# A change to a kernel

A Trainium2 kernel in raw Bass. Each change is traced through the code before it is run; then its result is given, and at the end why.

## The inputs

From the reference program:

~~~python
kernel_name = 'mk_macaron_d1_jaxref_r4_484ca6'
~~~

The reference program's inputs, by name, type and shape:

~~~text
L0_attn_x: float32 [32, 512, 256]
L0_attn_Wq: float32 [256, 256]
L0_attn_Wk: float32 [256, 256]
L0_attn_Wv: float32 [256, 256]
L0_attn_Wf: float32 [256, 256]
L0_attn_g_norm_w: float32 [64]
L0_attn_Wo: float32 [256, 256]
L0_ffn_m1: float32 [256, 64]
L0_ffn_m2: float32 [64, 16, 64]
L0_ffn_mb: float32 [16, 64]
L0_ffn_w1: float32 [256, 16, 64]
L0_ffn_w2: float32 [64, 16, 256]
L0_ffn_b2: float32 [256]
~~~

## The kernel

This version passes the check below. Parts that the changes do not touch are left out, as marked.

~~~python
from contextlib import ExitStack
import concourse.bass as bass
from concourse import mybir
P = 128
class Tile:
    def __init__(self, n0, base, tiles, i=None, unroll=2):
        self.n = n0 if i is None else i * unroll + n0
        self.row = self.n - base
        self.slot = n0 % 2
        self.half = n0 // 2 if i is None else i * (unroll // 2) + n0 // 2
        self.ring = n0 % 4
        self.chunk = (n0 - base) % 4
        self.seq = (n0 - base) // 4 if i is None else i * (unroll // 4) + (n0 - base) // 4
        self.last = base + tiles
    def has(self, lag):
        return not isinstance(self.n, int) or 0 <= self.n - lag < self.last
def after(eng, sem, tile, lag=0):
    if tile.has(lag):
        eng.wait_ge(sem, tile.n + (1 - lag))
# ... lines 20 to 25 stand in the diff
    def step(s, i=None):
        for stage, offset in stages:
# ... lines 28 to 39 left out
def build(nc, a, out, tiles, d_model, d_ff, d2, d_low, heads):
    f32, f16 = mybir.dt.float32, mybir.dt.float16
# ... lines 42 to 44 left out
    KD = d_model // P
    KF = d_ff // P
    GROUPS = d_ff // d2
    BANK = 512
# ... lines 49 to 54 left out
    S_ATT = 64.0
    HD = d_model // heads
    PAIRS = d_model // P
    CHUNKS = 4
    GATE = 1.0 / 8.0
# ... lines 60 to 62 left out
    with ctx:
        def sb(name, shape, dt=f32):
            return ctx.enter_context(nc.sbuf_tensor(name, shape, dt))
        def sem(name):
# ... lines 67 to 72 stand in the diff
        w1_hl = sb("w1_hl", [P, 2, KD, d_ff], f16)
        w2_hl = sb("w2_hl", [P, 2, KF, d_model], f16)
        m1_hl = sb("m1_hl", [P, 2, KD, P], f16)
# ... lines 76 to 82 left out
        ident32 = sb("ident32", [P, P])
        wqkfv_hl = sb("wqkfv_hl", [P, 2, KD, 4 * d_model], f16)
        wo_hl = sb("wo_hl", [P, 2, KD, d_model], f16)
        ramp16 = sb("ramp16", [P, P], f16)
# ... lines 87 to 92 left out
        x_out = sb("x_out", [P, 2, d_model])
        stats = sb("stats", [P, 2, 6])
        moments = sb("moments", [P, 2, 2])
        var_eps = sb("var_eps", [P, 2, 1])
# ... lines 97 to 103 stand in the diff
        loaded = {n: sem(f"loaded_{n}") for n in names + ["b2", "wqkfv", "wo", "g"]}
        mb_rows_placed = sem("mb_rows_placed")
        ident_zeroed, ident_made = sem("ident_zeroed"), sem("ident_made")
        consts_set = sem("consts_set")
        highs_made, lows_made = sem("highs_made"), sem("lows_made")
        mb_chain = sem("mb_chain")
        masks_zeroed, masks_made, wo_scaled = sem("masks_zeroed"), sem("masks_made"), sem("wo_scaled")
        with ExitStack() as staging:
            def st(name, shape, dt=f32):
                return staging.enter_context(nc.sbuf_tensor(name, shape, dt))
# ... lines 114 to 252 left out
        class Norm:
# ... lines 254 to 260 left out
            def load(self, sp, t, src_t):
                after(sp, self.centred, t, lag=2)
                sp.dma_start(x_in[:, t.slot], src_t[t.row]).then_inc(self.loaded[t.slot], 16)
            def stats(self, dve, t):
                after(dve, self.centred, t, lag=2)
                after(dve, self.var_eps_made, t, lag=2)
                after_dma(dve, self.loaded, t)
                nc.vector.bn_stats(stats[:, t.slot], x_in[:, t.slot]).then_inc(self.stats_made, 1)
            def aggregate(self, dve, t):
                if isinstance(t.n, int):
                    after(dve, self.stats_made, t)
                nc.vector.bn_aggr(moments[:, t.slot], stats[:, t.slot]).then_inc(self.moments_made, 1)
# ... lines 273 to 282 left out
            def high(self, act, t):
                after(act, self.rstd_made, t)
                after(act, self.centred, t)
                after(act, self.xT_done, t, lag=2)
                nc.scalar.activation(xn_hl[:, t.slot, 0], xc[:, t.slot], ACT.Copy,
                                     scale=rstd[:, t.slot]).then_inc(self.high_made, 1)
            def low(self, dve, t):
                after(dve, self.high_made, t)
                nc.vector.scalar_tensor_tensor(xn_hl[:, t.slot, 1], xc[:, t.slot], rstd[:, t.slot],
                                               xn_hl[:, t.slot, 0], ALU.mult,
                                               ALU.subtract).then_inc(self.low_made, 1)
            def transpose(self, pe, t, xT_ps):
                after(pe, self.low_made, t)
                after(pe, self.xT_made, t, lag=1)
                for part in range(2):
                    for k in range(KD):
                        at = (part * KD + k) * P
                        last = nc.tensor.transpose(xT_ps[:, at:at + P],
                                                   xn_hl[:, t.slot, part, k * P:(k + 1) * P], ident16[:, :])
# ... lines 302 to 308 stand in the diff
                for lp, rp in ((0, 0), (0, 1), (1, 0)):
                    last = nc.tensor.matmul(dst, left(lp, k), right(rp, k), start=(k == 0 and lp == rp),
                                            stop=(k == blocks - 1 and lp == 1))
            return last
        def ffn_phase(src, dst, base):
            src_t = src.rearrange("(t p) d -> t p d", p=P)
            dst_t = dst.rearrange("(t p) d -> t p d", p=P)
            UNROLL, LONGEST_LAG = 8, 2
            scope = ExitStack()
            def fb(name, shape, dt=f32):
                return scope.enter_context(nc.sbuf_tensor(f"{name}_{base}", shape, dt))
# ... lines 320 to 331 left out
            with nc.Block() as block:
# ... lines 333 to 337 left out
                    def store(t):
                        after(sp, out_made, t)
                        sp.dma_start(dst_t[t.row], x_out[:, t.slot]).then_inc(out_stored[t.slot], 16)
# ... lines 341 to 344 left out
                def _(pool):
                    def add_bias(t):
                        after_dma(pool, res_loaded, t)
                        nc.gpsimd.tensor_tensor(x_res[:, t.slot], x_res[:, t.slot], half_b2[:, :],
                                                ALU.add).then_inc(res_biased, 1)
                    pipeline(pool, [(lambda t: norm.centre(pool, t), 3), (add_bias, -1)],
                             tiles, base, UNROLL, LONGEST_LAG)
# ... lines 352 to 367 left out
                    def evacuate_xT(t):
                        after(act, mid_done, t, lag=2)
                        norm.evacuate(act, t, xT_ps)
# ... lines 371 to 418 left out
                def _(pe):
                    def mask_logits(t):
# ... lines 421 to 429 left out
                        last.then_inc(logits_done, 1)
                    def transpose_hot(t):
                        after(pe, onehot_made, t)
                        after(pe, hotT_made, t, lag=1)
                        for c in range(KF):
                            last = nc.tensor.transpose(hotT_ps[:, c * P:(c + 1) * P],
                                                       onehot[:, t.slot, c * P:(c + 1) * P], ident16[:, :])
                        last.then_inc(hotT_done, 1)
                    def up(t):
                        after(pe, mid_high_made, t, lag=1)
                        after(pe, mid_low_made, t, lag=1)
# ... lines 441 to 453 stand in the diff
                        after(pe, out_made, t, lag=1)
                        three(res_ps[:, 0:d_model],
                              lambda p, k: midT_hl[:, t.slot, p, k], lambda p, k: w2_hl[:, p, k],
                              KF).then_inc(res_done, 1)
                    def transpose_x(t):
                        after(pe, low_h1_made, t, lag=1)
                        after(pe, low_low_made, t, lag=1)
                        norm.transpose(pe, t, xT_ps)
                    pipeline(pe, [(mask_logits, 0), (up, 0), (low_rank, 1), (down, -1), (transpose_hot, 0),
# ... lines 463 to 469 stand in the diff
            D = d_model
# ... lines 471 to 495 stand in the diff
            decay_own = fb("decay_own", [P, 2, D])
            decay_col = fb("decay_col", [P, 2, PAIRS])
            St = fb("St", [P, 4, D])
            StT = fb("StT", [P, 2, PAIRS, P])
            PtT = fb("PtT", [P, 2, PAIRS, P])
            A_masked = fb("A_masked", [P, 2, PAIRS, P])
            B_masked = fb("B_masked", [P, 2, PAIRS, P])
# ... lines 503 to 509 left out
            Hk = fb("Hk", [P, PAIRS, P])
            Hk_sum = fb("Hk_sum", [P, PAIRS, P])
            Hv = fb("Hv", [P, PAIRS, P])
# ... lines 513 to 516 left out
            o_sum_eps = fb("o_sum_eps", [P, 2, heads])
            o_rms = fb("o_rms", [P, 2, heads])
# ... lines 519 to 533 stand in the diff
                "o_done", "o_raw_made", "o_sq_made", "o_sum_made", "o_sum_eps_made", "o_rms_made",
                "o_norm_made", "o_high_made", "o_low_made", "oT_done", "oT_made",
# ... lines 536 to 538 left out
            def pairs_of(ap):
                return ap.rearrange("p (a c) -> p a c", a=PAIRS)
            def per_head(ap):
                return ap.rearrange("p (h a) -> p h a", a=1).broadcast_to([P, heads, HD])
            def after_chunk(eng, sem, t, counted, lag=0):
                chunk = (t.chunk - lag) % CHUNKS
                if chunk in counted and t.has(lag):
                    seq = t.seq + (t.chunk - lag) // CHUNKS
                    eng.wait_ge(sem, seq * len(counted) + chunk - counted[0] + 1)
            LATER = range(1, CHUNKS)
            EARLIER = range(0, CHUNKS - 1)
            with nc.Block() as block:
                @block.sync
                def _(sp):
                    def load_residual(t):
                        after(sp, S["att_res_added"], t, lag=2)
                        sp.dma_start(x_res[:, t.slot], src_t[t.row]).then_inc(res_loaded[t.slot], 16)
# ... lines 556 to 562 stand in the diff
                @block.gpsimd
# ... lines 564 to 576 stand in the diff
                            after(pool, S["L_done"], t, lag=2)
                            nc.gpsimd.tensor_tensor(
                                pairs_of(decay_own[:, t.slot]), pairs_of(decay_rows[:, t.slot]),
                                own_head[:, :].rearrange("p (a c) -> p a c", a=1).broadcast_to([P, PAIRS, P]),
                                ALU.mult).then_inc(S["decay_own_made"], 1)
                    def weight(t):
                        after(pool, S["prob_made"], t)
                        after(pool, S["PtT_done"], t, lag=2)
                        nc.gpsimd.tensor_tensor(Pt[:, t.slot], prob[:, t.slot], expG[:, t.ring],
                                                ALU.mult).then_inc(S["Pt_made"], 1)
                    def rms(t):
# ... lines 588 to 594 left out
                                                ALU.pow).then_inc(S["o_rms_made"], 1)
                        after(pool, S["o_rms_made"], t)
# ... lines 597 to 648 stand in the diff
                        nc.scalar.activation(StT[:, t.slot], pairs_of(bank_sT[:, 0:D]), ACT.Copy
                                             ).then_inc(S["StT_made"], 1)
                    def square(t):
                        after(act, S["o_raw_made"], t)
# ... lines 653 to 663 stand in the diff
                        nc.scalar.activation(o_hl[:, t.slot, 0], o_norm[:, t.slot], ACT.Copy
                                             ).then_inc(S["o_high_made"], 1)
                    def softmax_exp(t):
# ... lines 667 to 669 left out
                        nc.scalar.activation(prob[:, t.slot], centred_logit[:, t.slot], ACT.Exp, scale=QK_SCALE
                                             ).then_inc(S["prob_made"], 1)
# ... lines 672 to 729 stand in the diff
                            dst[:, :, :, :], by_pair4,
                            causal[:, :].rearrange("p (z a t) -> p z a t", z=1, a=1).broadcast_to([P, 2, PAIRS, P]),
                            ALU.mult).then_inc(made, 1)
                    def mask_B(t):
                        after(dve, S["o_done"], t, lag=1)
                        mask_heads(B_masked, t, S["B_done"], S["B_made"])
                    def mask_A(t):
# ... lines 737 to 745 left out
                    def sum_squares(t):
# ... lines 747 to 749 left out
                    def add_Hv(t):
# ... lines 751 to 757 stand in the diff
                        else:
                            nc.vector.tensor_copy(Hv_sum[:, :, :], update).then_inc(S["Hv_sum_made"], 1)
                    def decay_Hv(t):
# ... lines 761 to 805 left out
                    def o_low(t):
                        after(dve, S["o_high_made"], t)
                        nc.vector.tensor_tensor(o_hl[:, t.slot, 1], o_norm[:, t.slot], o_hl[:, t.slot, 0],
                                                ALU.subtract).then_inc(S["o_low_made"], 1)
                    def make_St(t):
# ... lines 811 to 816 left out
                    def finish(t):
# ... lines 818 to 838 stand in the diff
                        for a in range(PAIRS):
# ... lines 840 to 850 stand in the diff
                            for a in range(PAIRS):
                                last = nc.tensor.matmul(bank_pair[:, z * BANK + a * P:z * BANK + (a + 1) * P],
                                                        left(rows, a), right(rows, a), start=True, stop=True)
                        last.then_inc(done, 1)
                    def products_B(t):
                        after(pe, S["PtT_made"], t)
# ... lines 857 to 880 stand in the diff
                                last = nc.tensor.matmul(bank_rows[:, at:at + HD], inner[:, z, a],
                                                        right[:, at:at + HD], start=(t.chunk == 0),
                                                        stop=True,
                                                        skip_group_check=True)
# ... lines 885 to 896 stand in the diff
                        after_chunk(pe, S["Hk_sum_made"], t, EARLIER, lag=1)
                        for a in range(PAIRS):
                            last = nc.tensor.transpose(bank_sT[:, a * P:(a + 1) * P],
                                                       St[:, t.ring, a * P:(a + 1) * P], ident32[:, :])
# ... lines 901 to 950 stand in the diff
                                        last = nc.tensor.matmul(bank_16[:, a:a + 1],
                                                                gates[:, part, a * P:(a + 1) * P], ones[:, 0:1],
                                                                start=(n == 0 and part == 0),
                                                                stop=(n == 1 and part == 1))
# ... lines 955 to 971 stand in the diff
        res_loaded, out_stored = pair("res_loaded"), pair("out_stored")
        low_done, low_high_made = sem("low_done"), sem("low_high_made")
        low_h1_made, low_low_made = sem("low_h1_made"), sem("low_low_made")
        logits_done, runmax_made, step_made = sem("logits_done"), sem("runmax_made"), sem("step_made")
        onehot_made, mid_done = sem("onehot_made"), sem("mid_done")
        mid_high_made, mid_low_made, masked = sem("mid_high_made"), sem("mid_low_made"), sem("masked")
        hotT_done, hotT_made = sem("hotT_done"), sem("hotT_made")
        res_done, res_biased, out_made = sem("res_done"), sem("res_biased"), sem("out_made")
# ... lines 980 to 986 stand in the diff
    "g": "L0_attn_g_norm_w", "Wo": "L0_attn_Wo", "m1": "L0_ffn_m1", "m2": "L0_ffn_m2", "mb": "L0_ffn_mb",
# ... lines 988 to 1003 left out
    tokens, d_model = arrays["in_L0_attn_x"].shape
# ... lines 1005 to 1010 left out
~~~

## The check

Each version is built for the chip and then run in the instruction-level simulator with its race detector on. The run must end, and the outputs must be finite and agree with the reference within bounds. A version can fail by a data race, a semaphore race, a deadlock, NaN or inf, wrong values, a read of memory that it has not written, or a refusal by the build. The simulator fills memory that was never written with NaN and refuses most reads of bytes that still belong to an earlier tile.

## Change 1, to the kernel above

~~~diff
--- before.py
+++ after.py
@@ -20,6 +20,9 @@
 def after_dma(eng, sems, tile, lag=0):
     if tile.has(lag):
         eng.wait_ge(sems[tile.slot], tile.half * 16 + 16 * (1 - lag // 2))
+def after_ring_dma(eng, sems, tile, lag=0):
+    if tile.has(lag):
+        eng.wait_ge(sems[tile.ring], tile.seq * 16 + 16 * (1 - lag // 4))
 def pipeline(eng, stages, tiles, base, unroll, longest_lag):
     low = min(o for _, o in stages)
     high = max(o for _, o in stages)
@@ -67,6 +70,8 @@
             return ctx.enter_context(nc.semaphore(name))
         def pair(name):
             return [sem(f"{name}0"), sem(f"{name}1")]
+        def four(name):
+            return [sem(f"{name}{r}") for r in range(4)]
         def psum(scope, name, cols, dt=f32):
             return scope.enter_context(nc.psum_tensor(name, [P, cols], dt))
         ident16 = sb("ident16", [P, P], f16)
@@ -97,7 +102,7 @@
         rstd = sb("rstd", [P, 2, 1])
         xc = sb("xc", [P, 2, d_model])
         xn_hl = sb("xn_hl", [P, 2, 2, d_model], f16)
-        xT_hl = sb("xT_hl", [P, 2, 2, KD, P], f16)
+        xT_hl = sb("xT_hl", [P, 4, 2, KD, P], f16)
         step = sb("step", [P, 2, GROUPS, d2 + 2], f16)
         low_h1 = sb("low_h1", [P, 2, P], f16)
         names = ["w1", "w2", "m1", "m2", "mb"]
@@ -302,7 +307,7 @@
                 last.then_inc(self.xT_done, 1)
             def evacuate(self, act, t, xT_ps):
                 after(act, self.xT_done, t)
-                nc.scalar.activation(xT_hl[:, t.slot], xT_ps, ACT.Copy).then_inc(self.xT_made, 1)
+                nc.scalar.activation(xT_hl[:, t.ring], xT_ps, ACT.Copy).then_inc(self.xT_made, 1)
         def three(dst, left, right, blocks):
             last = None
             for k in range(blocks):
@@ -441,13 +446,13 @@
                         for c in range(KF):
                             cols = slice(c * P, (c + 1) * P)
                             last = three(mid_ps[:, cols], lambda p, k: w1_hl[:, p, k, cols],
-                                         lambda p, k: xT_hl[:, t.slot, p, k], KD)
+                                         lambda p, k: xT_hl[:, t.ring, p, k], KD)
                         last.then_inc(mid_done, 1)
                     def low_rank(t):
                         after(pe, norm.xT_made, t)
                         after(pe, low_low_made, t, lag=1)
                         after(pe, low_h1_made, t, lag=1)
-                        three(low_ps, lambda p, k: m1_hl[:, p, k], lambda p, k: xT_hl[:, t.slot, p, k],
+                        three(low_ps, lambda p, k: m1_hl[:, p, k], lambda p, k: xT_hl[:, t.ring, p, k],
                               KD).then_inc(low_done, 1)
                     def down(t):
                         after(pe, masked, t)
@@ -463,7 +468,79 @@
                                   (transpose_x, 2)],
                              tiles, base, UNROLL, LONGEST_LAG)
             scope.close()
-        def attention_phase(src, dst):
+        def project_phase(src, projected):
+            src_t = src.rearrange("(t p) d -> t p d", p=P)
+            base, UNROLL, LONGEST_LAG = 0, 4, 4
+            D = d_model
+            scope = ExitStack()
+            bank_qk = [psum(scope, f"project_qk{s}", BANK) for s in range(2)]
+            bank_fv = [psum(scope, f"project_fv{s}", BANK) for s in range(2)]
+            bank_xT = [psum(scope, f"project_xT{s}", BANK) for s in range(2)]
+            xT_ps = [b[:, :].bitcast(f16)[:, 0:2 * D] for b in bank_xT]
+            qkfv_out = scope.enter_context(nc.sbuf_tensor("qkfv_out", [P, 4, 4, D], f32))
+            norm = Norm("project")
+            qk_projected, fv_projected = sem("qk_projected"), sem("fv_projected")
+            swish_made, fv_scaled = sem("swish_made"), sem("fv_scaled")
+            qkfv_stored = four("qkfv_stored")
+            with nc.Block() as block:
+                @block.sync
+                def _(sp):
+                    def store(t):
+                        after(sp, swish_made, t)
+                        after(sp, fv_scaled, t)
+                        sp.dma_start(projected[t.row], qkfv_out[:, t.ring]).then_inc(qkfv_stored[t.ring], 16)
+                    pipeline(sp, [(lambda t: norm.load(sp, t, src_t), 6), (store, 0)],
+                             tiles, base, UNROLL, LONGEST_LAG)
+                    for r in range(4):
+                        sp.wait_ge(qkfv_stored[r], 16 * tiles // 4)
+                @block.gpsimd
+                def _(pool):
+                    pipeline(pool, [(lambda t: norm.centre(pool, t), 5)], tiles, base, UNROLL, LONGEST_LAG)
+                @block.vector
+                def _(dve):
+                    pipeline(dve, [(lambda t: norm.stats(dve, t), 5), (lambda t: norm.low(dve, t), 4),
+                                   (lambda t: norm.aggregate(dve, t), 5)],
+                             tiles, base, UNROLL, LONGEST_LAG)
+                @block.scalar
+                def _(act):
+                    nc.scalar.preload_act_table_set("silu_and_others")
+                    def evacuate_xT(t):
+                        after(act, fv_projected, t, lag=4)
+                        norm.evacuate(act, t, xT_ps[t.slot])
+                    def swish(t):
+                        after(act, qk_projected, t)
+                        after_ring_dma(act, qkfv_stored, t, lag=4)
+                        nc.scalar.activation(qkfv_out[:, t.ring, 0:2],
+                                             bank_qk[t.slot][:, :].rearrange("p (n d) -> p n d", n=2),
+                                             ACT.Silu, scale=1.0 / S_ATT).then_inc(swish_made, 1)
+                    def scale_fv(t):
+                        after(act, fv_projected, t)
+                        nc.scalar.activation(qkfv_out[:, t.ring, 2:4],
+                                             bank_fv[t.slot][:, :].rearrange("p (n d) -> p n d", n=2),
+                                             ACT.Copy, scale=1.0 / S_ATT).then_inc(fv_scaled, 1)
+                    pipeline(act, [(lambda t: norm.high(act, t), 4), (evacuate_xT, 2), (swish, 0), (scale_fv, 0)],
+                             tiles, base, UNROLL, LONGEST_LAG)
+                @block.tensor
+                def _(pe):
+                    def transpose_x(t):
+                        norm.transpose(pe, t, xT_ps[t.slot])
+                    def project_qk(t):
+                        after(pe, norm.xT_made, t)
+                        after(pe, swish_made, t, lag=2)
+                        for a in range(PAIRS):
+                            cols = slice(a * P, (a + 1) * P)
+                            three(bank_qk[t.slot][:, cols], lambda p, k: wqkfv_hl[:, p, k, cols],
+                                  lambda p, k: xT_hl[:, t.ring, p, k], KD)
+                        three(bank_qk[t.slot][:, D:2 * D], lambda p, k: xT_hl[:, t.ring, p, k],
+                              lambda p, k: wqkfv_hl[:, p, k, D:2 * D], KD).then_inc(qk_projected, 1)
+                    def project_fv(t):
+                        after(pe, fv_scaled, t, lag=2)
+                        three(bank_fv[t.slot][:, :], lambda p, k: xT_hl[:, t.ring, p, k],
+                              lambda p, k: wqkfv_hl[:, p, k, 2 * D:4 * D], KD).then_inc(fv_projected, 1)
+                    pipeline(pe, [(project_qk, 0), (transpose_x, 3), (project_fv, 0)],
+                             tiles, base, UNROLL, LONGEST_LAG)
+            scope.close()
+        def attention_phase(src, projected, dst):
             src_t = src.rearrange("(t p) d -> t p d", p=P)
             dst_t = dst.rearrange("(t p) d -> t p d", p=P)
             base, UNROLL, LONGEST_LAG = 0, 4, 4
@@ -471,25 +548,23 @@
             scope = ExitStack()
             def fb(name, shape, dt=f32):
                 return scope.enter_context(nc.sbuf_tensor(name, shape, dt))
-            bank_qk = psum(scope, "bank_qk", BANK)
-            bank_fv = psum(scope, "bank_fv", BANK)
+            bank_out = psum(scope, "bank_out", BANK)
+            bank_G = psum(scope, "bank_G", BANK)
             bank_16 = psum(scope, "bank_16", BANK)
-            bank_qkT = psum(scope, "bank_qkT", BANK)
+            bank_kT = psum(scope, "bank_kT", BANK)
             bank_pair = psum(scope, "bank_pair", 2 * BANK)
             bank_rows = psum(scope, "bank_rows", BANK)
             bank_sT = psum(scope, "bank_sT", BANK)
-            xT_ps = bank_16[:, 0:BANK].bitcast(f16)[:, 0:2 * D]
+            oT_ps = bank_16[:, 0:BANK].bitcast(f16)[:, 0:2 * D]
             by_pair = bank_pair[:, :].rearrange("p (z c) -> p z c", z=2)[:, :, 0:PAIRS * P]
             by_pair4 = by_pair.rearrange("p z (a t) -> p z a t", a=PAIRS)
             qkfv = fb("qkfv", [P, 4, 4, D])
-            absneg = fb("absneg", [P, 2, 3, D])
-            lnone = fb("lnone", [P, 2, 3, D])
-            logsig = fb("logsig", [P, 2, 3, D])
+            absneg = fb("absneg", [P, 2, D])
+            lnone = fb("lnone", [P, 2, D])
+            logsig = fb("logsig", [P, 2, D])
             gate_hl = fb("gate_hl", [P, 2, 2, D], f16)
             keep = fb("keep", [P, 2, D])
-            sig = fb("sig", [P, 2, 2, D])
-            qk = fb("qk", [P, 4, 2, D])
-            qkT = fb("qkT", [P, 2, 2 * PAIRS, P])
+            kT = fb("kT", [P, 2, PAIRS, P])
             expG = fb("expG", [P, 4, D])
             expnG = fb("expnG", [P, 2, D])
             decay_rows = fb("decay_rows", [P, 2, D])
@@ -519,15 +594,13 @@
             o_norm = fb("o_norm", [P, 2, D])
             o_hl = fb("o_hl", [P, 2, 2, D], f16)
             oT = fb("oT", [P, 2, 2, KD, P], f16)
-            norm = Norm("att")
+            qkfv_loaded = four("qkfv_loaded")
             res_loaded, out_stored = pair("att_res_loaded"), pair("att_out_stored")
             S = {n: sem(n) for n in (
-                "fv_done", "gates_made", "qk_done", "qk_raw_made",
                 "gate_abs", "gate_exp", "gate_ln", "gate_logsig", "gate_high", "gate_low", "keep_made",
-                "qk_abs", "qk_exp", "qk_ln", "qk_logsig", "sig_made", "qk_made",
                 "G_done", "expG_made", "expnG_made", "decay_rows_made", "decay_own_made",
                 "decay_col_done", "decay_col_made", "St_made",
-                "qkT_done", "qkT_made", "A_done", "A_made", "StT_done", "StT_made",
+                "kT_done", "kT_made", "A_done", "A_made", "StT_done", "StT_made",
                 "L_done", "logit_made", "top_made", "logit_centred", "prob_made", "total_made",
                 "inv_total_made", "Pt_made", "PtT_done", "PtT_made", "B_done", "B_made",
                 "Hk_update_done", "Hk_sum_made", "Hk_made", "Hv_update_done", "Hv_sum_made", "Hv_made",
@@ -556,7 +629,10 @@
                     def store(t):
                         after(sp, S["att_res_added"], t)
                         sp.dma_start(dst_t[t.row], x_out[:, t.slot]).then_inc(out_stored[t.slot], 16)
-                    pipeline(sp, [(lambda t: norm.load(sp, t, src_t), 4), (store, -2), (load_residual, -1)],
+                    def load_qkfv(t):
+                        after(sp, S["o_done"], t, lag=4)
+                        sp.dma_start(qkfv[:, t.ring], projected[t.row]).then_inc(qkfv_loaded[t.ring], 16)
+                    pipeline(sp, [(load_residual, -1), (store, -2), (load_qkfv, 3)],
                              tiles, base, UNROLL, LONGEST_LAG)
                     for s in range(2):
                         sp.wait_ge(out_stored[s], 16 * tiles // 2)
@@ -564,13 +640,8 @@
                 def _(pool):
                     def gate_low(t):
                         after(pool, S["gate_high"], t)
-                        nc.gpsimd.tensor_tensor(gate_hl[:, t.slot, 1], logsig[:, t.slot, 2], gate_hl[:, t.slot, 0],
+                        nc.gpsimd.tensor_tensor(gate_hl[:, t.slot, 1], logsig[:, t.slot], gate_hl[:, t.slot, 0],
                                                 ALU.subtract).then_inc(S["gate_low"], 1)
-                    def swish(t):
-                        after(pool, S["sig_made"], t)
-                        after(pool, S["o_done"], t, lag=4)
-                        nc.gpsimd.tensor_tensor(qk[:, t.ring], qkfv[:, t.ring, 0:2], sig[:, t.slot],
-                                                ALU.mult).then_inc(S["qk_made"], 1)
                     def own_decay(t):
                         if t.chunk:
                             after_chunk(pool, S["decay_rows_made"], t, LATER)
@@ -597,52 +668,36 @@
                         after(pool, S["o_low_made"], t, lag=2)
                         nc.gpsimd.tensor_tensor(heads_of(o_norm[:, t.slot]), heads_of(o_raw[:, t.slot]),
                                                 per_head(o_rms[:, t.slot]), ALU.mult).then_inc(S["o_norm_made"], 1)
-                    pipeline(pool, [(rms, -2), (gate_low, 1), (lambda t: norm.centre(pool, t), 3), (swish, 1),
-                                    (weight, 0), (own_decay, 1)],
+                    pipeline(pool, [(rms, -2), (gate_low, 1), (weight, 0), (own_decay, 1)],
                              tiles, base, UNROLL, LONGEST_LAG)
                 @block.scalar
                 def _(act):
+                    nc.scalar.preload_act_table_set("natural_log_exp_and_others")
                     def evacuate_PtT(t):
                         after(act, S["PtT_done"], t)
                         after(act, S["o_done"], t, lag=2)
                         nc.scalar.activation(PtT[:, t.slot], pairs_of(bank_sT[:, 0:D]), ACT.Copy
                                              ).then_inc(S["PtT_made"], 1)
-                    def evacuate_fv(t):
-                        after(act, S["fv_done"], t)
-                        after(act, S["o_done"], t, lag=4)
-                        nc.scalar.activation(qkfv[:, t.ring, 2:4], bank_fv[:, :].rearrange("p (n d) -> p n d", n=2),
-                                             ACT.Copy, scale=1.0 / S_ATT).then_inc(S["gates_made"], 1)
                     def gate_softplus(t):
                         after(act, S["gate_abs"], t)
-                        nc.scalar.activation(absneg[:, t.slot, 2], absneg[:, t.slot, 2], ACT.Exp
+                        nc.scalar.activation(absneg[:, t.slot], absneg[:, t.slot], ACT.Exp
                                              ).then_inc(S["gate_exp"], 1)
                         after(act, S["gate_exp"], t)
-                        nc.scalar.activation(lnone[:, t.slot, 2], absneg[:, t.slot, 2], ACT.Ln, bias=1.0
+                        nc.scalar.activation(lnone[:, t.slot], absneg[:, t.slot], ACT.Ln, bias=1.0
                                              ).then_inc(S["gate_ln"], 1)
-                    def evacuate_qkT(t):
-                        after(act, S["qkT_done"], t)
-                        nc.scalar.activation(qkT[:, t.slot], bank_qkT[:, :].rearrange("p (a t) -> p a t", t=P),
-                                             ACT.Copy).then_inc(S["qkT_made"], 1)
-                    def evacuate_qk(t):
-                        after(act, S["qk_done"], t)
-                        nc.scalar.activation(qkfv[:, t.ring, 0:2], bank_qk[:, :].rearrange("p (n d) -> p n d", n=2),
-                                             ACT.Copy, scale=1.0 / S_ATT).then_inc(S["qk_raw_made"], 1)
+                    def evacuate_kT(t):
+                        after(act, S["kT_done"], t)
+                        nc.scalar.activation(kT[:, t.slot], pairs_of(bank_kT[:, 0:D]), ACT.Copy
+                                             ).then_inc(S["kT_made"], 1)
                     def gate_high(t):
                         after(act, S["gate_logsig"], t)
                         after(act, S["G_done"], t, lag=1)
                         after_chunk(act, S["decay_col_done"], t, LATER, lag=1)
-                        nc.scalar.activation(gate_hl[:, t.slot, 0], logsig[:, t.slot, 2], ACT.Copy
+                        nc.scalar.activation(gate_hl[:, t.slot, 0], logsig[:, t.slot], ACT.Copy
                                              ).then_inc(S["gate_high"], 1)
                         after(act, S["St_made"], t, lag=2)
-                        nc.scalar.activation(keep[:, t.slot], logsig[:, t.slot, 2], ACT.Exp, scale=GATE
+                        nc.scalar.activation(keep[:, t.slot], logsig[:, t.slot], ACT.Exp, scale=GATE
                                              ).then_inc(S["keep_made"], 1)
-                    def qk_softplus(t):
-                        after(act, S["qk_abs"], t)
-                        nc.scalar.activation(absneg[:, t.slot, 0:2], absneg[:, t.slot, 0:2], ACT.Exp
-                                             ).then_inc(S["qk_exp"], 1)
-                        after(act, S["qk_exp"], t)
-                        nc.scalar.activation(lnone[:, t.slot, 0:2], absneg[:, t.slot, 0:2], ACT.Ln, bias=1.0
-                                             ).then_inc(S["qk_ln"], 1)
                     def evacuate_StT(t):
                         after(act, S["StT_done"], t)
                         after(act, S["B_done"], t, lag=2)
@@ -653,11 +708,6 @@
                         after(act, S["o_sum_made"], t, lag=2)
                         nc.scalar.activation(o_sq[:, t.slot], o_raw[:, t.slot], ACT.Square
                                              ).then_inc(S["o_sq_made"], 1)
-                    def sigmoid(t):
-                        after(act, S["qk_logsig"], t)
-                        after(act, S["qk_made"], t, lag=2)
-                        nc.scalar.activation(sig[:, t.slot], logsig[:, t.slot, 0:2], ACT.Exp
-                                             ).then_inc(S["sig_made"], 1)
                     def o_high(t):
                         after(act, S["o_norm_made"], t)
                         after(act, S["oT_done"], t, lag=2)
@@ -672,58 +722,41 @@
                     def exp_sums(t):
                         after(act, S["G_done"], t)
                         after(act, S["Pt_made"], t, lag=4)
-                        nc.scalar.activation(expnG[:, t.slot], bank_fv[:, 0:D], ACT.Exp, scale=-1.0
+                        nc.scalar.activation(expnG[:, t.slot], bank_G[:, 0:D], ACT.Exp, scale=-1.0
                                              ).then_inc(S["expnG_made"], 1)
-                        nc.scalar.activation(expG[:, t.ring], bank_fv[:, 0:D], ACT.Exp).then_inc(S["expG_made"], 1)
+                        nc.scalar.activation(expG[:, t.ring], bank_G[:, 0:D], ACT.Exp).then_inc(S["expG_made"], 1)
                         if t.chunk:
-                            nc.scalar.activation(decay_rows[:, t.slot], bank_fv[:, D:2 * D], ACT.Exp
+                            nc.scalar.activation(decay_rows[:, t.slot], bank_G[:, D:2 * D], ACT.Exp
                                                  ).then_inc(S["decay_rows_made"], 1)
                     def evacuate_oT(t):
                         after(act, S["oT_done"], t)
                         after(act, S["proj_done"], t, lag=2)
-                        nc.scalar.activation(oT[:, t.slot], xT_ps, ACT.Copy).then_inc(S["oT_made"], 1)
+                        nc.scalar.activation(oT[:, t.slot], oT_ps, ACT.Copy).then_inc(S["oT_made"], 1)
                     def exp_decay_col(t):
                         if t.chunk:
                             after_chunk(act, S["decay_col_done"], t, LATER)
                             after_chunk(act, S["Hv_made"], t, LATER, lag=2)
                             nc.scalar.activation(decay_col[:, t.slot], bank_16[:, 0:PAIRS], ACT.Exp
                                                  ).then_inc(S["decay_col_made"], 1)
-                    def evacuate_xT(t):
-                        after(act, S["qk_done"], t, lag=2)
-                        norm.evacuate(act, t, xT_ps)
-                    pipeline(act, [(evacuate_qkT, 0), (evacuate_fv, 1), (gate_softplus, 1), (o_high, -2),
-                                   (evacuate_qk, 1), (evacuate_StT, 0), (gate_high, 1), (evacuate_oT, -2),
-                                   (evacuate_PtT, -1), (qk_softplus, 1), (softmax_exp, 0), (exp_decay_col, 1),
-                                   (sigmoid, 1), (evacuate_xT, 2), (exp_sums, 1), (lambda t: norm.high(act, t), 3),
-                                   (square, -1)],
+                    pipeline(act, [(evacuate_kT, 0), (gate_softplus, 1), (o_high, -2), (evacuate_StT, 0),
+                                   (gate_high, 1), (evacuate_oT, -2), (evacuate_PtT, -1), (softmax_exp, 0),
+                                   (exp_decay_col, 1), (exp_sums, 1), (square, -1)],
                              tiles, base, UNROLL, LONGEST_LAG)
                 @block.vector
                 def _(dve):
-                    def negated_abs(t, which, made):
-                        x = qkfv[:, t.ring, which]
-                        nc.vector.scalar_tensor_tensor(absneg[:, t.slot, which], x, -1.0, x, ALU.mult,
-                                                       ALU.min).then_inc(made, 1)
-                    def log_sigmoid(t, which, made):
-                        nc.vector.scalar_tensor_tensor(logsig[:, t.slot, which], qkfv[:, t.ring, which], 0.0,
-                                                       lnone[:, t.slot, which], ALU.min,
-                                                       ALU.subtract).then_inc(made, 1)
                     def gate_abs(t):
-                        after(dve, S["gates_made"], t)
+                        after_ring_dma(dve, qkfv_loaded, t)
                         after(dve, S["gate_ln"], t, lag=2)
-                        negated_abs(t, 2, S["gate_abs"])
+                        gate = qkfv[:, t.ring, 2]
+                        nc.vector.scalar_tensor_tensor(absneg[:, t.slot], gate, -1.0, gate, ALU.mult,
+                                                       ALU.min).then_inc(S["gate_abs"], 1)
                     def gate_logsig(t):
                         after(dve, S["gate_ln"], t)
                         after(dve, S["gate_low"], t, lag=2)
                         after(dve, S["keep_made"], t, lag=2)
-                        log_sigmoid(t, 2, S["gate_logsig"])
-                    def qk_abs(t):
-                        after(dve, S["qk_raw_made"], t)
-                        after(dve, S["qk_ln"], t, lag=2)
-                        negated_abs(t, slice(0, 2), S["qk_abs"])
-                    def qk_logsig(t):
-                        after(dve, S["qk_ln"], t)
-                        after(dve, S["sig_made"], t, lag=2)
-                        log_sigmoid(t, slice(0, 2), S["qk_logsig"])
+                        nc.vector.scalar_tensor_tensor(logsig[:, t.slot], qkfv[:, t.ring, 2], 0.0,
+                                                       lnone[:, t.slot], ALU.min,
+                                                       ALU.subtract).then_inc(S["gate_logsig"], 1)
                     def mask_heads(dst, t, done, made):
                         after(dve, done, t)
                         nc.vector.tensor_tensor(
@@ -751,7 +784,7 @@
                         if t.chunk == CHUNKS - 1:
                             return
                         after_chunk(dve, S["Hv_update_done"], t, EARLIER)
-                        update = pairs_of(bank_qkT[:, 0:D])
+                        update = pairs_of(bank_kT[:, 0:D])
                         if t.chunk:
                             nc.vector.tensor_tensor(Hv_sum[:, :, :], Hv[:, :, :], update, ALU.add
                                                     ).then_inc(S["Hv_sum_made"], 1)
@@ -818,21 +851,15 @@
                         after(dve, S["proj_done"], t)
                         after_dma(dve, res_loaded, t)
                         after_dma(dve, out_stored, t, lag=2)
-                        nc.vector.scalar_tensor_tensor(x_out[:, t.slot], bank_qk[:, 0:D], HD ** 0.5 / S_ATT,
+                        nc.vector.scalar_tensor_tensor(x_out[:, t.slot], bank_out[:, 0:D], HD ** 0.5 / S_ATT,
                                                        x_res[:, t.slot], ALU.mult, ALU.add
                                                        ).then_inc(S["att_res_added"], 1)
-                    pipeline(dve, [(lambda t: norm.stats(dve, t), 3), (gate_abs, 1), (mask_A, 0), (gate_logsig, 1),
-                                   (o_low, -2), (qk_abs, 1), (scale_logits, 0),
-                                   (lambda t: norm.aggregate(dve, t), 3), (qk_logsig, 1), (mask_B, -1),
-                                   (totals, 0), (add_Hv, -1), (add_Hk, 0), (divide_o, -1),
-                                   (lambda t: norm.low(dve, t), 3), (make_St, 1), (sum_squares, -1), (finish, -2),
-                                   (decay_Hk, 1), (decay_Hv, -1)],
+                    pipeline(dve, [(gate_abs, 1), (mask_A, 0), (o_low, -2), (gate_logsig, 1), (scale_logits, 0),
+                                   (mask_B, -1), (totals, 0), (add_Hv, -1), (add_Hk, 0), (divide_o, -1),
+                                   (make_St, 1), (sum_squares, -1), (finish, -2), (decay_Hk, 1), (decay_Hv, -1)],
                              tiles, base, UNROLL, LONGEST_LAG)
                 @block.tensor
                 def _(pe):
-                    def project(dst, t, first, last):
-                        return three(dst, lambda p, k: xT_hl[:, t.slot, p, k],
-                                     lambda p, k: wqkfv_hl[:, p, k, first * D:last * D], KD)
                     def transpose_Pt(t):
                         after(pe, S["Pt_made"], t)
                         after(pe, S["StT_made"], t, lag=-1)
@@ -840,11 +867,6 @@
                             last = nc.tensor.transpose(bank_sT[:, a * P:(a + 1) * P], Pt[:, t.slot, a * P:(a + 1) * P],
                                                        ident32[:, :])
                         last.then_inc(S["PtT_done"], 1)
-                    def project_fv(t):
-                        after(pe, norm.xT_made, t)
-                        after(pe, S["expG_made"], t, lag=1)
-                        after_chunk(pe, S["decay_rows_made"], t, LATER, lag=1)
-                        project(bank_fv[:, :], t, 2, 4).then_inc(S["fv_done"], 1)
                     def head_products(t, left, right, done):
                         for z in range(2):
                             rows = slice(z * HD, (z + 1) * HD)
@@ -857,24 +879,19 @@
                         after(pe, S["A_made"], t, lag=-1)
                         head_products(t, lambda r, a: StT[r, t.slot, a], lambda r, a: PtT[r, t.slot, a],
                                       S["B_done"])
-                    def transpose_qk(t):
-                        after(pe, S["qk_made"], t)
+                    def transpose_k(t):
+                        after_ring_dma(pe, qkfv_loaded, t)
                         after_chunk(pe, S["Hv_sum_made"], t, EARLIER, lag=2)
-                        for n in range(2):
-                            for a in range(PAIRS):
-                                at = (n * PAIRS + a) * P
-                                last = nc.tensor.transpose(bank_qkT[:, at:at + P],
-                                                           qk[:, t.ring, n, a * P:(a + 1) * P], ident32[:, :])
-                        last.then_inc(S["qkT_done"], 1)
-                    def project_qk(t):
-                        after(pe, S["att_res_added"], t, lag=4)
-                        project(bank_qk[:, :], t, 0, 2).then_inc(S["qk_done"], 1)
+                        for a in range(PAIRS):
+                            last = nc.tensor.transpose(bank_kT[:, a * P:(a + 1) * P],
+                                                       qkfv[:, t.ring, 1, a * P:(a + 1) * P], ident32[:, :])
+                        last.then_inc(S["kT_done"], 1)
                     def with_state(t, left, state, made, inner, ready, right, done):
                         after_chunk(pe, made, t, LATER)
                         after(pe, ready, t)
                         for a in range(PAIRS):
                             if t.chunk:
-                                nc.tensor.matmul(bank_rows[:, a * P:(a + 1) * P], left[:, t.slot, a], state[:, a],
+                                nc.tensor.matmul(bank_rows[:, a * P:(a + 1) * P], left[:, a], state[:, a],
                                                  start=True, stop=True)
                             for z in range(2):
                                 at = a * P + z * HD
@@ -885,12 +902,12 @@
                         last.then_inc(done, 1)
                     def read_out(t):
                         after(pe, S["logit_made"], t, lag=-1)
-                        with_state(t, PtT, Hv, S["Hv_made"], B_masked, S["B_made"], qkfv[:, t.ring, 3], S["o_done"])
+                        with_state(t, PtT[:, t.slot], Hv, S["Hv_made"], B_masked, S["B_made"], qkfv[:, t.ring, 3], S["o_done"])
                     def products_A(t):
-                        after(pe, S["qkT_made"], t)
+                        after(pe, S["kT_made"], t)
                         after(pe, S["B_made"], t, lag=2)
-                        head_products(t, lambda r, a: qkT[r, t.slot, PAIRS + a], lambda r, a: qkT[r, t.slot, a],
-                                      S["A_done"])
+                        qT = pairs_of(qkfv[:, t.ring, 0])
+                        head_products(t, lambda r, a: kT[r, t.slot, a], lambda r, a: qT[r, a], S["A_done"])
                     def transpose_St(t):
                         after(pe, S["St_made"], t)
                         after(pe, S["PtT_made"], t, lag=2)
@@ -901,50 +918,52 @@
                         last.then_inc(S["StT_done"], 1)
                     def update_Hv(t):
                         if t.chunk < CHUNKS - 1:
-                            after(pe, S["qkT_made"], t, lag=-1)
+                            after(pe, S["kT_made"], t, lag=-1)
                             for a in range(PAIRS):
                                 cols = slice(a * P, (a + 1) * P)
-                                last = nc.tensor.matmul(bank_qkT[:, cols], St[:, t.ring, cols],
+                                last = nc.tensor.matmul(bank_kT[:, cols], St[:, t.ring, cols],
                                                         qkfv[:, t.ring, 3, cols], start=True, stop=True)
                             last.then_inc(S["Hv_update_done"], 1)
                     def logits(t):
                         after(pe, S["o_raw_made"], t, lag=2)
-                        with_state(t, qkT, Hk, S["Hk_made"], A_masked, S["A_made"], St[:, t.ring], S["L_done"])
+                        with_state(t, pairs_of(qkfv[:, t.ring, 0]), Hk, S["Hk_made"], A_masked, S["A_made"], St[:, t.ring], S["L_done"])
                     def update_Hk(t):
                         if t.chunk < CHUNKS - 1:
                             after(pe, S["PtT_made"], t, lag=1)
                             after(pe, S["StT_made"], t)
                             for a in range(PAIRS):
                                 cols = slice(a * P, (a + 1) * P)
-                                last = nc.tensor.matmul(bank_sT[:, cols], qk[:, t.ring, 1, cols], St[:, t.ring, cols],
+                                last = nc.tensor.matmul(bank_sT[:, cols], qkfv[:, t.ring, 1, cols], St[:, t.ring, cols],
                                                         start=True, stop=True)
                             last.then_inc(S["Hk_update_done"], 1)
                     def transpose_o(t):
                         after(pe, S["o_low_made"], t)
-                        after(pe, norm.xT_made, t, lag=-3)
+                        after_chunk(pe, S["decay_col_made"], t, LATER, lag=-2)
                         for part in range(2):
                             for k in range(KD):
                                 at = (part * KD + k) * P
-                                last = nc.tensor.transpose(xT_ps[:, at:at + P], o_hl[:, t.slot, part, k * P:(k + 1) * P],
+                                last = nc.tensor.transpose(oT_ps[:, at:at + P], o_hl[:, t.slot, part, k * P:(k + 1) * P],
                                                            ident16[:, :])
                         last.then_inc(S["oT_done"], 1)
                     def log_gate_sums(t):
                         after(pe, S["gate_low"], t)
+                        after(pe, S["expG_made"], t, lag=1)
+                        after_chunk(pe, S["decay_rows_made"], t, LATER, lag=1)
                         now = gate_hl[:, t.slot]
                         before = gate_hl[:, 1 - t.slot]
                         for part in range(2):
-                            last = nc.tensor.matmul(bank_fv[:, 0:D], ramp16[:, :], now[:, part],
+                            last = nc.tensor.matmul(bank_G[:, 0:D], ramp16[:, :], now[:, part],
                                                     start=(part == 0), stop=(part == 1))
                         if t.chunk:
                             terms = [(late16, before), (early16, now)]
                             for n, (ones, gates) in enumerate(terms):
                                 for part in range(2):
-                                    last = nc.tensor.matmul(bank_fv[:, D:2 * D], ones[:, :], gates[:, part],
+                                    last = nc.tensor.matmul(bank_G[:, D:2 * D], ones[:, :], gates[:, part],
                                                             start=(n == 0 and part == 0), stop=(n == 1 and part == 1))
                         last.then_inc(S["G_done"], 1)
                         if t.chunk:
                             after(pe, S["oT_made"], t, lag=3)
-                            after(pe, norm.xT_made, t)
+                            after_chunk(pe, S["decay_col_made"], t, LATER, lag=1)
                             for a in range(PAIRS):
                                 for n, (ones, gates) in enumerate(terms):
                                     for part in range(2):
@@ -955,17 +974,12 @@
                             last.then_inc(S["decay_col_done"], 1)
                     def project_out(t):
                         after(pe, S["oT_made"], t)
-                        after(pe, S["qk_raw_made"], t, lag=-3)
-                        three(bank_qk[:, 0:D], lambda p, k: oT[:, t.slot, p, k], lambda p, k: wo_hl[:, p, k],
+                        after(pe, S["att_res_added"], t, lag=1)
+                        three(bank_out[:, 0:D], lambda p, k: oT[:, t.slot, p, k], lambda p, k: wo_hl[:, p, k],
                               KD).then_inc(S["proj_done"], 1)
-                    def transpose_x(t):
-                        after_chunk(pe, S["decay_col_made"], t, LATER, lag=1)
-                        after(pe, S["oT_made"], t, lag=4)
-                        norm.transpose(pe, t, xT_ps)
-                    pipeline(pe, [(transpose_qk, 0), (project_fv, 1), (products_A, 0), (project_qk, 1),
-                                  (transpose_St, 0), (logits, 0), (transpose_o, -2), (transpose_Pt, -1),
-                                  (update_Hv, -1), (log_gate_sums, 1), (products_B, -1), (update_Hk, 0),
-                                  (transpose_x, 2), (project_out, -2), (read_out, -1)],
+                    pipeline(pe, [(transpose_k, 0), (products_A, 0), (transpose_St, 0), (logits, 0),
+                                  (transpose_o, -2), (transpose_Pt, -1), (update_Hv, -1), (log_gate_sums, 1),
+                                  (products_B, -1), (update_Hk, 0), (project_out, -2), (read_out, -1)],
                              tiles, base, UNROLL, LONGEST_LAG)
             scope.close()
         norm = Norm("ffn")
@@ -980,7 +994,9 @@
         x1 = nc.dram_tensor("x1", [tiles * P, d_model], f32, kind="Internal").ap()
         x2 = nc.dram_tensor("x2", [tiles * P, d_model], f32, kind="Internal").ap()
         ffn_phase(a["x"], x1, 0)
-        attention_phase(x1, x2)
+        projected = nc.dram_tensor("projected", [tiles, P, 4, d_model], f32, kind="Internal").ap()
+        project_phase(x1, projected)
+        attention_phase(x1, projected, x2)
         ffn_phase(x2, out, tiles)
 INPUTS = {
     "x": "L0_attn_x", "Wq": "L0_attn_Wq", "Wk": "L0_attn_Wk", "Wv": "L0_attn_Wv", "Wf": "L0_attn_Wf",
~~~

### Trace

1. Hunks in order.
 - `after_ring_dma` and `four`: waits on four DMA semaphores by `t.ring` and `t.seq`.
 - `xT_hl`: 2 slots become 4, with `evacuate`, `up` and `low_rank` re-indexed by `t.ring`.
 - New `project_phase`: six PSUM banks, `qkfv_out`, a `Norm("project")`, 4 plain semaphores and 4 ring ones. It writes `projected`.
 - Attention buffers: `qk`, `sig`, `qkT` go. `kT`, `bank_out`, `bank_G`, `bank_kT`, `oT_ps` come in, and `absneg`, `lnone`, `logsig` shrink.
 - Sync: `load_qkfv`. Pool: `swish` goes. Scalar: five stages go. Vector: `gate_abs` and `gate_logsig` inlined, `o_low` moved ahead of `gate_logsig`.
 - Tensor: projections and `transpose_x` go, `transpose_k` comes in, and waits of `transpose_o`, `log_gate_sums`, `project_out` change.
 - Driver: `projected` DRAM tensor and the call order.

2. Sizes. `bank_qk` is split as `n=2` into D columns, so 2D = 512 and D = 256; PAIRS = KD = 2. Project uses 2+2+2 = 6 banks. Attention uses out, G, 16, kT, pair (2), rows, sT = 8, the count it had. `xT_hl` grows from 2 to 4 KiB per partition. Attention loses 8 (`qk`) + 4 (`sig`) + 2 (`qkT`) + 12 KiB; `qkfv_out` is 16 KiB in its own scope. FFN gains only the 2 KiB; its total cannot be formed. Semaphores: ten keys removed, 4+4+4 added, one Norm swapped for another; net +2.

3. Ring counts. `wait_ge(sems[ring], seq*16 + 16*(1 - lag//4))`: tile 5 has ring 1, seq 1, so lag 0 waits 32 (the second DMA there) and lag 4 waits 16 (tile 1's). Unroll 4 adds one per trip to `seq`, matching one DMA per ring per trip. Only one DMA per ring semaphore can be in flight: store(t) follows swish(t), which waits for store(t-4), and load(t) waits `o_done`(t-4), which depends on load(t-4). No partial-increment mixture arises.

4. Is the q layout right? `three(bank_qk[..cols], wqkfv_hl[..cols], xT_hl)` gives W.T @ xT: features on partitions, tokens on columns, block a at `a*P`. That is what `transpose_qk` used to produce for q. k comes from lhsT = xT, so tokens are on partitions, columns D:2D. f and v are 2D:4D, as before. `Silu` with scale 1/64 gives x·sigmoid(x), which the old exp(log-sigmoid) times x computed. In each `three` group the start is only at (0,0), k = 0 and the stop at (1,0), k = 1. Groups in one bank are sequential, so a later clear of written-bits loses no data.

5. Project buffers, tile 6. `evacuate_xT(6)` overwrites ring 2 of tile 2; `after(act, fv_projected, t, lag=4)` covers `project_fv(2)`, and `project_qk(2)` was issued earlier on the tensor queue. The Trainium skill's TensorE page states that matmuls complete in program order. `project_fv` has no xT wait, but `project_qk` of the same tile waited `xT_made` earlier on that queue. `bank_qk[0]` is freed by `swish_made` lag 2, `bank_fv[0]` by `fv_scaled` lag 2. `xT_ps[0]` is more than covered by `xT_made` lag 1. `swish(6)` waits store(2); `scale_fv(6)` follows it on the scalar queue, so its half of ring 2 is free as well. Store waits both producers.

6. Can the project queues cycle? At step u tensor runs `project_qk(u)`, `transpose_x(u+3)`, `project_fv(u)`; scalar runs high(u+4), evacuate(u+2), swish(u), scale(u). `transpose_x(u+3)` needs low(u+3) (vector u-1) and `xT_made`(u+2), scalar u's second stage. That needs `xT_done`(u+2) from tensor u-1. high(u+4) needs centred(u+4), pool u-1, and `xT_done`(u+2). swish(u) needs the first tensor stage. Sync's load(u+6) needs centred(u+4), with store(u) behind it; nothing needed for centring at pool u-1 waits on store(u). No cycle appears in the printed waits; the inside of `centre` is left out.

7. Hand-over through DRAM. The sync queue ends with `wait_ge(qkfv_stored[r], 16 * tiles // 4)`, which is 16 per store on that ring when tiles is a multiple of four, before the Block closes. The first `load_qkfv` is in the next Block. Shape `[P, 4, D]` matches on both sides.

8. `qkfv` reuse. `load_qkfv(t)` waits `o_done`(t-4). Tensor readers of t-4: transpose_k, products_A, logits, update_Hk at an earlier step, update_Hv(-1) earlier in the same step as read_out(-1), which increments `o_done`. Vector readers `gate_abs` and `gate_logsig` lead to gate_high, G and hence `o_done`. First reads: `after_ring_dma` on vector in `gate_abs` and on tensor in `transpose_k`, each ahead of its queue's other readers. At sync step u, load(u+3) needs read_out(u-1) at tensor u, and its first consumer is vector step u+2; no cycle.

9. `bank_kT`: transpose_k(u) waits Hv_sum(u-2); update_Hv(u-1) waits `kT_made`(u). `kT` slot: evacuation of t follows `kT_done`(t), issued after products_A(t-2). Operands `kT[r, slot, a]` and `qT[r, a]` are both f32, 64 rows at the same start partition. `left[:, a]` matches both callers after the slot was moved out.

10. `bank_G`: `log_gate_sums(t)` now carries `expG_made` lag 1 and decay_rows lag 1, formerly on `project_fv`. For chunk 0, lag 1 gives chunk 3, seq-1: 3(seq-1)+3 = 3·seq, correct. expnG precedes expG on the scalar queue, which the ScalarE strict FIFO covers.

11. `bank_16` lost its intermediary `xT_made` waits. Does transpose_o(u-2), at step u, overwrite an unread `oT_ps` of u-3? `log_gate_sums(u)` waits that only if chunk(u) is non-zero. For chunk 0 the tensor queue has still passed `project_out(u-3)` at step u-1, which has `after(pe, S["oT_made"], t)`. Closed. Does it overwrite unread decay columns? `after_chunk(decay_col_made, LATER, lag=-2)` waits tile u; when chunk(u) = 0 the last columns are tile u-1's, waited by transpose_o(u-3) one step before. At the end, transpose_o(last-2) has no wait, but transpose_o(last-3) waited tile last-1. First trip: transpose_o(0) waits tile 2; tile 1 was waited by log_gate_sums(2).

12. The reverse: decay sums of u+1 at step u wait `oT_made` lag 3 = u-2, transposed earlier in that step, and decay_col lag 1 = u. For chunk 1 that latter wait is skipped, but tile 0 of a group writes no columns. Bank clear.

13. Does the lag -2 wait deadlock? decay_col(u) is made at scalar step u-1 from tensor step u-1, before tensor step u. The scalar, tensor and pool orders keep their remaining relative order. `o_low(u-2)` now precedes `gate_logsig(u+1)`: it needs o_high(u-2), behind gate_softplus(u+1), whose `gate_abs` is first on vector; rms(u-2) is first on pool. No loop. project_out's `att_res_added` lag 1 frees `bank_out` from finish(u-3), vector step u-1.

14. `absneg` is freed by `gate_ln` lag 2, `logsig` by gate_low and keep lag 2; `lnone`(t) is written after gate_abs(t), queued behind gate_logsig(t-2). In FFN a ring of 4 with unroll 8 is consistent and only loosens reuse.

15. `preload_act_table_set("silu_and_others")`: the Trainium skill lists Silu as a function but does not name this set, so a refusal cannot be excluded, nor is one shown.

16. Weighing: no fault follows from printed lines. The riskiest access is transpose_o into `bank_16`, closed by `project_out`'s `oT_made` wait and the lag -2 wait. The residue is the table-set name and left-out lines. The forecast is a pass.

Verdict before the run: it passes the check (chance of passing: 83 in 100).

### Result

The version failed with a data race.

~~~text
RaceCondition: Single-core race (core 0)
READ(stats) without proper synchronization with prior op WRITE(stats) which is DVE instruction #1310, but this READ is only synchronized with DVE instructions through #1309.
Prior Instruction I-4749 : DVE BNStats wait:S[project_x_loaded1]>=R[DVE_tmp_4746] out=[dt.float32@stats_set+6:[[12, 128], [1, 6]]] in=[dt.float32@x_in_set+256:[[512, 128], [1, 256]]]  update:S[project_stats_made]++1
Current Instruction I-4754 : DVE BNStatsAggregate out=[dt.float32@moments_set+2:[[4, 128], [1, 2]]] in=[dt.float32@stats_set+6:[[12, 128], [1, 6]]]  update:S[project_moments_made]++1
  Fil
~~~

## Trying a fix

The cut message names project's `stats` slot 1. I-4749, DVE #1310, is the loop's `bn_stats`: its wait takes a register. I-4754 is `bn_aggr` on those six values and carries no wait, because `aggregate` waits for `stats_made` only if `t.n` is an int. The change's vector list, `stats` 5, `low` 4, `aggregate` 5, sets this off. Between write and read only `low(u+4)` waits, for `high_made(u+4)`. That chain follows the previous tile's `aggregate`, likely #1309, and cannot cover `stats(u+5)`. The old attention list had more stages between, whose waits likely covered it. A repair must order the read after its own tile's `bn_stats`. Making the wait in `aggregate` unconditional does so for every stage list, including the FFN's; reordering would again rest on indirect cover.

~~~diff
--- before.py
+++ after.py
@@ -273,6 +273,5 @@
                 nc.vector.bn_stats(stats[:, t.slot], x_in[:, t.slot]).then_inc(self.stats_made, 1)
             def aggregate(self, dve, t):
-                if isinstance(t.n, int):
-                    after(dve, self.stats_made, t)
+                after(dve, self.stats_made, t)
                 nc.vector.bn_aggr(moments[:, t.slot], stats[:, t.slot]).then_inc(self.moments_made, 1)
             def centre(self, pool, t):
~~~

`stats_made` rises once per tile, so waiting for `t.n + 1` counts exactly this tile's `bn_stats`, in the loop as in the unrolled parts. The vector queue issues `stats(t)` before `aggregate(t)`, so no cycle arises; the FFN's unrolled tiles already take this wait. No memory or semaphore is added, only loop waits with register values. The risk is a second fault: similar elided waits in the left-out lines of `centre` or attention, or a Silu mismatch. A pass is more likely than not. Chance of passing: 72 in 100.

The patched version passed the check.

The run confirms that waiting for the tile's own `stats_made` closes the race and that no further fault shows; the patched version was not run on a chip. It cures the fault and gives up no part of the change. It also adds the wait in the FFN loop, which this failure did not show to need it; a wait in project's list alone is another place. The path from `high_made` to the previous `aggregate` was a guess at left-out lines.

## Why change 1 failed

The rule comes from the message: a Vector read of bytes that an earlier Vector instruction wrote needs a synchronisation reaching that instruction; queue order is not enough.

Before the change the attention list protected the loop. `gate_abs` followed `stats`, and `gate_logsig` waited for `gate_ln`, made from that `gate_abs`, before `aggregate`.

For a chip the matter is open. The Trainium skill's VectorE page says that the drain does not make a same-engine read-after-write safe, but reports that one intervening Vector op removed the staleness measured, and `low` intervenes; `bn_stats` is not among its cases.

The trace in hindsight. No step visited `stats` followed by `aggregate` on the vector queue. Step 6 asked "Can the project queues cycle?" and named the vector queue only for `low(u+3)`, so the new three-stage vector list was not traced. Step 2 took the reuse of `Norm` as a count, "one Norm swapped for another", and no step asked whether its ordering came along. The printed guard `if isinstance(t.n, int)` shows that it does not. Comparing the two vector lists would have shown the `gate_abs`, `gate_ln`, `gate_logsig` round trip gone and `low`, one tile behind, in its place.

Step 16's "no fault follows from printed lines" is false for that reason, and its riskiest access, `bank_16`, was not the one that failed. Step 15's doubt over the table set is settled for the build and simulator by the patched version. The buffer, semaphore and ring counts hold on recount. Step 1's "five stages go" fits the removed functions, but six entries leave the scalar list, `norm.high` among them. The step also leaves out that `norm.centre` goes from pool and `norm.stats`, `norm.aggregate`, `norm.low`, `qk_abs` and `qk_logsig` from vector.

To carry over. When a helper that omits a same-engine wait inside the loop is used in another stage list, check that some wait between the Vector write and the Vector read still reaches the write of that same tile, not the previous one.
